# Start-up of the attention phase: weight staging moved from the q buffer to the exponent buffer, and the per-head Wv/Wo products deferred into the first batch

A Trainium2 kernel in raw Bass, reviewed for correctness before it was run.

## The reference

~~~python
import numpy as np
import jax
import jax.numpy as jnp
def _softmax(x, axis=-1):
    return jax.nn.softmax(x, axis=axis)
def _gelu(x):
    return jax.nn.gelu(x, approximate=True)
def _silu(x):
    return jax.nn.silu(x)
def _sigmoid(x):
    return jax.nn.sigmoid(x)
def _layernorm(x, axis=-1, eps=1e-05):
    m = jnp.mean(x, axis=axis, keepdims=True)
    v = jnp.var(x, axis=axis, keepdims=True)
    return (x - m) / jnp.sqrt(v + eps)
def _scatter_add(tgt, idx, src, axis=0):
    return tgt.at[idx].add(src)
def _segment_sum(src, seg, n):
    return jax.ops.segment_sum(src, seg, n)
kernel_name = 'mk_xattn_ffn_d1_seqx_r4_0ca18f'
def setup_inputs(seed: int=0):
    np.random.seed(seed)
    _w = jnp.asarray
    def _rec_inputs():
        import jax
        import jax.numpy as jnp
        _rk = jax.random.key(seed)
        x = -0.0003929 + 0.9999 * jax.random.normal(jax.random.fold_in(_rk, 1), (16, 128, 1024), jnp.float32)
        _lenS = 128 - jax.random.randint(jax.random.fold_in(_rk, 7), (16,), 0, max(1, 128 // 4) + 1, jnp.int32)
        _lenS2 = 128 - jax.random.randint(jax.random.fold_in(_rk, 8), (16,), 0, max(1, 128 // 4) + 1, jnp.int32)
        _ctx_4096P = jax.random.normal(jax.random.fold_in(_rk, 11), (16, 16, 1024), jnp.float32)
        _ctx_4096c = jax.random.dirichlet(jax.random.fold_in(_rk, 511), 0.3 * jnp.ones((16,), jnp.float32), (16, 128))
        _ctx_4096t = jnp.einsum('bsk,bkd->bsd', _ctx_4096c, _ctx_4096P)
        _ctx_4096t = _ctx_4096t * jax.lax.rsqrt(jnp.mean(jnp.square(_ctx_4096t)) + 1e-12) * 0.953939
        ctx_4096 = 2.81802e-05 + 1.00001 * (_ctx_4096t + 0.3 * jax.random.normal(jax.random.fold_in(_rk, 611), (16, 128, 1024), jnp.float32))
        return (x, ctx_4096)
    x, ctx_4096 = _rec_inputs()
    def _L0_xattn_setup():
        import jax, jax.numpy as jnp
        import numpy as np
        DIM = 128
        HEADS = 8
        DIM_HEAD = 64
        HIDDEN = HEADS * DIM_HEAD
        SCALE = DIM_HEAD ** (-0.5)
        key = jax.random.key(seed)
        ks = jax.random.split(key, 9)
        b, n = (8, 1024)
        std = 1.0 / np.sqrt(DIM)
        return {'q': jax.random.normal(ks[0], (b, DIM, n), jnp.float32), 'k': jax.random.normal(ks[1], (b, DIM, n), jnp.float32), 'v': jax.random.normal(ks[2], (b, DIM, n), jnp.float32), 'Wq': jax.random.normal(ks[3], (HIDDEN, DIM), jnp.float32) * std, 'Wk': jax.random.normal(ks[4], (HIDDEN, DIM), jnp.float32) * std, 'Wv': jax.random.normal(ks[5], (HIDDEN, DIM), jnp.float32) * std, 'Wo': jax.random.normal(ks[6], (DIM, HIDDEN), jnp.float32) * (1.0 / np.sqrt(HIDDEN)), 'bo': jax.random.normal(ks[7], (DIM,), jnp.float32) * 0.01, 'g': jnp.ones((1, DIM, 1), jnp.float32)}
    _L0_xattn_all = _L0_xattn_setup()
    _L0_xattn_in = {k: v for k, v in _L0_xattn_all.items() if k in ('Wq', 'Wk', 'Wv', 'Wo', 'bo', 'g')}
    del _L0_xattn_all
    def _L0_ffn_setup():
        import jax, jax.numpy as jnp
        import numpy as np
        HID, BOT, RDIM, NSLOT, K, VB = (1024, 64, 48, 256, 8, 64)
        TAU_LOW, TAU_HIGH, EARLY_EXIT = (0.5, 2.0, 0.05)
        def _uncertainty(h, Wu1, bu1, Wu2, bu2):
            var = jnp.var(h, axis=-1)
            log_var = jnp.log1p(var)
            norm_var = log_var / (jnp.mean(log_var) + 1e-06)
            learned = (jax.nn.gelu(h @ Wu1.T + bu1) @ Wu2.T + bu2)[..., 0]
            return jnp.clip(norm_var * 0.5 + jax.nn.sigmoid(learned) * 2.5, 0.0, 5.0)
        key = jax.random.key(seed)
        ks = jax.random.split(key, 12)
        B, S = (2, 512)
        return {'hidden_states': jax.random.normal(ks[0], (B, S, HID), dtype=jnp.float32), 'Wq': jax.random.normal(ks[1], (BOT, HID), dtype=jnp.float32) / np.sqrt(HID), 'Wr': jax.random.normal(ks[2], (RDIM, BOT), dtype=jnp.float32) / np.sqrt(BOT), 'aux_keys': jax.random.normal(ks[3], (NSLOT, BOT), dtype=jnp.float32) * 0.01, 'aux_values': jax.random.normal(ks[4], (NSLOT, HID), dtype=jnp.float32) * 0.02, 'Wvd': jax.random.normal(ks[5], (VB, HID), dtype=jnp.float32) * 0.1 / np.sqrt(HID), 'Wvu': jax.random.normal(ks[6], (HID, VB), dtype=jnp.float32) * 0.1 / np.sqrt(VB), 'Wu1': jax.random.normal(ks[7], (HID // 4, HID), dtype=jnp.float32) / np.sqrt(HID), 'bu1': jnp.zeros((HID // 4,), dtype=jnp.float32), 'Wu2': jax.random.normal(ks[8], (1, HID // 4), dtype=jnp.float32) * 0.01, 'bu2': jnp.zeros((1,), dtype=jnp.float32), 'gate_w1': jnp.float32(0.5), 'gate_bias': jnp.float32(-1.0), 'log_rel': jnp.zeros((NSLOT,), dtype=jnp.float32)}
    _L0_ffn_all = _L0_ffn_setup()
    _L0_ffn_in = {k: v for k, v in _L0_ffn_all.items() if k in ('Wq', 'Wr', 'aux_keys', 'aux_values', 'Wvd', 'Wvu', 'Wu1', 'bu1', 'Wu2', 'bu2', 'gate_w1', 'gate_bias', 'log_rel')}
    del _L0_ffn_all
    return {'x': x, 'ctx_4096': ctx_4096, 'L0_xattn_Wq': _L0_xattn_in['Wq'], 'L0_xattn_Wk': _L0_xattn_in['Wk'], 'L0_xattn_Wv': _L0_xattn_in['Wv'], 'L0_xattn_Wo': _L0_xattn_in['Wo'], 'L0_xattn_bo': _L0_xattn_in['bo'], 'L0_xattn_g': _L0_xattn_in['g'], 'L0_ffn_Wq': _L0_ffn_in['Wq'], 'L0_ffn_Wr': _L0_ffn_in['Wr'], 'L0_ffn_aux_keys': _L0_ffn_in['aux_keys'], 'L0_ffn_aux_values': _L0_ffn_in['aux_values'], 'L0_ffn_Wvd': _L0_ffn_in['Wvd'], 'L0_ffn_Wvu': _L0_ffn_in['Wvu'], 'L0_ffn_Wu1': _L0_ffn_in['Wu1'], 'L0_ffn_bu1': _L0_ffn_in['bu1'], 'L0_ffn_Wu2': _L0_ffn_in['Wu2'], 'L0_ffn_bu2': _L0_ffn_in['bu2'], 'L0_ffn_gate_w1': _L0_ffn_in['gate_w1'], 'L0_ffn_gate_bias': _L0_ffn_in['gate_bias'], 'L0_ffn_log_rel': _L0_ffn_in['log_rel']}
def reference(x, ctx_4096, L0_xattn_Wq, L0_xattn_Wk, L0_xattn_Wv, L0_xattn_Wo, L0_xattn_bo, L0_xattn_g, L0_ffn_Wq, L0_ffn_Wr, L0_ffn_aux_keys, L0_ffn_aux_values, L0_ffn_Wvd, L0_ffn_Wvu, L0_ffn_Wu1, L0_ffn_bu1, L0_ffn_Wu2, L0_ffn_bu2, L0_ffn_gate_w1, L0_ffn_gate_bias, L0_ffn_log_rel):
    import jax
    import jax.numpy as jnp
    def _L0_xattn_ref(q, k, v, Wq, Wk, Wv, Wo, bo, g):
        import jax, jax.numpy as jnp
        import numpy as np
        DIM = 128
        HEADS = 8
        DIM_HEAD = 64
        HIDDEN = HEADS * DIM_HEAD
        SCALE = DIM_HEAD ** (-0.5)
        b = q.shape[0]
        qh = jnp.einsum('bcn,oc->bon', q, Wq).reshape(b, HEADS, DIM_HEAD, -1)
        kh = jnp.einsum('bcn,oc->bon', k, Wk).reshape(b, HEADS, DIM_HEAD, -1)
        vh = jnp.einsum('bcn,oc->bon', v, Wv).reshape(b, HEADS, DIM_HEAD, -1)
        qh = jax.nn.softmax(qh, axis=-2) * SCALE
        kh = jax.nn.softmax(kh, axis=-1)
        context = jnp.einsum('bhdn,bhen->bhde', kh, vh)
        out = jnp.einsum('bhde,bhdn->bhen', context, qh)
        out = out.reshape(b, HIDDEN, -1)
        out = jnp.einsum('bcn,oc->bon', out, Wo) + bo[None, :, None]
        norm = jnp.maximum(jnp.sqrt(jnp.sum(out * out, axis=1, keepdims=True)), 1e-12)
        return out / norm * g * np.sqrt(DIM)
    def _L0_ffn_ref(hidden_states, Wq, Wr, aux_keys, aux_values, Wvd, Wvu, Wu1, bu1, Wu2, bu2, gate_w1, gate_bias, log_rel):
        import jax, jax.numpy as jnp
        import numpy as np
        HID, BOT, RDIM, NSLOT, K, VB = (1024, 64, 48, 256, 8, 64)
        TAU_LOW, TAU_HIGH, EARLY_EXIT = (0.5, 2.0, 0.05)
        def _uncertainty(h, Wu1, bu1, Wu2, bu2):
            var = jnp.var(h, axis=-1)
            log_var = jnp.log1p(var)
            norm_var = log_var / (jnp.mean(log_var) + 1e-06)
            learned = (jax.nn.gelu(h @ Wu1.T + bu1) @ Wu2.T + bu2)[..., 0]
            return jnp.clip(norm_var * 0.5 + jax.nn.sigmoid(learned) * 2.5, 0.0, 5.0)
        query = hidden_states @ Wq.T
        rq = query @ Wr.T
        rk = aux_keys @ Wr.T
        router_scores = jnp.einsum('bsr,nr->bsn', rq, rk) / np.sqrt(RDIM) + log_rel
        top_scores, top_idx = jax.lax.top_k(router_scores, K)
        sel_keys = aux_keys[top_idx]
        attn = jnp.einsum('bsd,bskd->bsk', query, sel_keys) / np.sqrt(BOT) + log_rel[top_idx]
        w = jax.nn.softmax(attn, axis=-1)
        sel_vals = aux_values[top_idx]
        aux_out = jnp.einsum('bsk,bskh->bsh', w, sel_vals)
        aux_out = aux_out @ Wvd.T @ Wvu.T
        u = _uncertainty(hidden_states, Wu1, bu1, Wu2, bu2)
        u_norm = jnp.clip((u - TAU_LOW) / (TAU_HIGH - TAU_LOW), 0.0, 1.0)
        gate = jax.nn.sigmoid(gate_w1 * u_norm + gate_bias)
        gate = jnp.where(gate < EARLY_EXIT, 0.0, gate)
        return hidden_states + gate[..., None] * aux_out
    x = x + _L0_xattn_ref(_layernorm(x, axis=-1), ctx_4096, ctx_4096, L0_xattn_Wq, L0_xattn_Wk, L0_xattn_Wv, L0_xattn_Wo, L0_xattn_bo, L0_xattn_g)
    x = x + _L0_ffn_ref(_layernorm(x, axis=-1), L0_ffn_Wq, L0_ffn_Wr, L0_ffn_aux_keys, L0_ffn_aux_values, L0_ffn_Wvd, L0_ffn_Wvu, L0_ffn_Wu1, L0_ffn_bu1, L0_ffn_Wu2, L0_ffn_bu2, L0_ffn_gate_w1, L0_ffn_gate_bias, L0_ffn_log_rel)
    return x
_drawn_inputs = setup_inputs
def setup_inputs(seed=0):
    import zlib
    import numpy as np
    out = dict(_drawn_inputs(seed))
    spreads = {'L0_xattn_g': (1.0, 0.2), 'L0_ffn_bu1': (0.0, 2.0), 'L0_ffn_log_rel': (0.0, 2.0)}
    factors = {'L0_ffn_Wq': 64.0,
     'L0_ffn_Wr': 64.0,
     'L0_ffn_aux_keys': 63.089,
     'L0_ffn_aux_values': 62.484,
     'L0_ffn_Wvd': 62.958,
     'L0_ffn_Wvu': 62.297,
     'L0_ffn_Wu1': 64.0,
     'L0_ffn_Wu2': 64.0}
    for name, (base, spread) in spreads.items():
        noise = np.random.default_rng([zlib.crc32(name.encode()), seed]).standard_normal(out[name].shape)
        drawn = base * np.exp(spread * noise) if base else spread * noise
        out[name] = jnp.asarray(drawn.astype(out[name].dtype))
    for name, factor in factors.items():
        out[name] = (out[name] * factor).astype(out[name].dtype)
    return out
~~~

## The kernel before

This version passed the check below.

Parts that the change does not touch are left out, as marked.

~~~python
import concourse.bass as bass
from concourse import mybir
from contextlib import ExitStack
F32 = mybir.dt.float32
F32R = mybir.dt.float32r
ALU = mybir.AluOpType
ACT = mybir.ActivationFunctionType
AX = mybir.AxisListType.X
P = 128
B = 16
C = 128
N = 1024
H, DH = 8, 64
HD = H * DH
T = HD // P
DL = DH // T
J = N // P
HALF = N // 2
LN_EPS = 1e-5
NORM_FLOOR = 1e-24
BOT, RDIM, NSLOT, TOPK, VB = 64, 48, 256, 8, 64
UH = N // 4
G = 4
GT = G * C
NEG = -3.0e38
TAU_LOW, TAU_HIGH, EARLY_EXIT = 0.5, 2.0, 0.05
def wait(engine, sem, value):
    if isinstance(value, int) and value <= 0:
        return
    engine.wait_ge(sem, value)
def place(h):
    return (h % 2) * (H // 2) + h // 2
def attention_ffn_kernel(nc, x, ctx_4096, L0_xattn_Wq, L0_xattn_Wk, L0_xattn_Wv, L0_xattn_Wo, L0_xattn_bo,
# ... lines 34 to 37 left out
    with ctx:
        def sb(name, shape, dt=F32, scope=ctx):
            return scope.enter_context(nc.sbuf_tensor(name, shape, dt))
        def sem(name):
            return ctx.enter_context(nc.semaphore(name))
        X = sb("x_all", [P, B, N])
# ... lines 44 to 48 left out
        def ps(name, shape):
            return ctx.enter_context(nc.psum_tensor(name, shape, F32))
        slot = [ps("slot0", [P, N]), ps("slot1", [P, N])]
        bcast = ps("bcast", [P, N])
        work = ps("work", [P, N])
        bank6, bank7 = work[:, 0:HALF], work[:, HALF:N]
        bank_q, bank_g = bcast[:, 0:HALF], bcast[:, HALF:N]
        NS = 1
        k_slot = [slot[0], slot[1], slot[1], slot[1]]
# ... lines 58 to 62 left out
        ctx_lo = sb("ctx_lo", [P, N], F32R, att)
        WqT = [sb(f"WqT{s}", [P, HD], F32R, att) for s in ("_hi", "_lo")]
        WkT = [sb(f"WkT{s}", [P, HD], F32R, att) for s in ("_hi", "_lo")]
        ctx_in = sb("ctx_in", [P, N], scope=att)
        qred = sb("qred", [P, N], scope=att)
        qsb = sb("qsb", [P, T, N], scope=att)
        ek = sb("ek", [P, 2, N], scope=att)
        ekT = sb("ekT", [P, J, HD], scope=att)
        ctxT = sb("ctxT", [P, J, C], scope=att)
        qtot = sb("qtot", [P, N], scope=att)
        eq = sb("eq", [P, T, N], scope=att)
        U = sb("U", [P, H, C], scope=att)
        g_sb = sb("g_sb", [P, HD], scope=att)
        m_sb = sb("m_sb", [P, HD], scope=att)
        mt_sb = sb("mt_sb", [P, T, C], scope=att)
        o_sb = sb("o_sb", [P, N], scope=att)
        r_sb = sb("r_sb", [P, N], scope=att)
        sq_sb = sb("sq_sb", [P, N], scope=att)
        t_sb = sb("t_sb", [P, N], scope=att)
        l2c = sb("l2c", [P, J], scope=att)
        rn = sb("rn", [P, J], scope=att)
        rn_hl = sb("rn_hl", [P, 2 * J * H], F32R, att)
        rnT = sb("rnT", [P, P], F32R, att)
        sel_q = sb("sel_q", [P, J, P], F32R, att)
        same_head = sb("same_head", [P, P], scope=att)
        qm = sb("qm", [P, J * H], scope=att)
        qm_hl = sb("qm_hl", [P, 2 * J * H], F32R, att)
        qmT = sb("qmT", [P, P], F32R, att)
        nkm = sb("nkm", [P, T], scope=att)
        ksum = sb("ksum", [P, T], scope=att)
        krec = sb("krec", [P, T], scope=att)
        kscale = sb("kscale", [P, T], scope=att)
        st1 = sb("st1", [P, 12], scope=att)
        st2 = sb("st2", [P, 12], scope=att)
        mv1 = sb("mv1", [P, 2], scope=att)
        mv2 = sb("mv2", [P, 2], scope=att)
        ve = sb("ve", [P, 1], scope=att)
        rstd = sb("rstd", [P, 1], scope=att)
        nb = sb("nb", [P, 1], scope=att)
        bo = sb("bo", [P, 1], scope=att)
        g_in = sb("g_in", [P, 1], scope=att)
        gs = sb("gs", [P, 1], scope=att)
        Wq_in = qsb[:, 0, 0:HD].rearrange("p (t c) -> p t c", t=T)
        Wk_in = qsb[:, 0, HD:N].rearrange("p (t c) -> p t c", t=T)
        Wv_in = qsb[:, 1, 0:HD].rearrange("p (t c) -> p t c", t=T)
        Wo_in = qsb[:, 1, HD:N]
        WoT = qsb[:, 2, 0:HD].rearrange("p (t c) -> p t c", t=T)
        selq_in = eq[:, 0, :].rearrange("p (j q) -> p j q", j=J)
        att.close()
        ffn = ExitStack()
        Wu1_in = sb("Wu1_in", [P, UH // P, N], scope=ffn)
        Wqv_in = sb("Wqv_in", [P, N], scope=ffn)
        values_in = sb("values_in", [P, NSLOT // P, N], scope=ffn)
        Wvu_in = sb("Wvu_in", [P, J, VB], scope=ffn)
        keys_in = sb("keys_in", [P, NSLOT // P, BOT], scope=ffn)
        Wr_in = sb("Wr_in", [RDIM, BOT], scope=ffn)
        bu1 = sb("bu1", [P, UH], scope=ffn)
        Wu2 = sb("Wu2", [P, UH], scope=ffn)
        bu2 = sb("bu2", [P, 1], scope=ffn)
        gate_w = sb("gate_w", [P, 1], scope=ffn)
        gate_b = sb("gate_b", [P, 1], scope=ffn)
        WuqT = [sb(f"WuqT{s}", [P, J, UH + BOT], F32R, ffn) for s in ("_hi", "_lo")]
        WvdT = sb("WvdT", [P, J, VB], scope=ffn)
        valuesT = sb("valuesT", [P, J, NSLOT], scope=ffn)
        WvuT = sb("WvuT", [P, N], scope=ffn)
        WrT = sb("WrT", [BOT, RDIM], scope=ffn)
        keysT = sb("keysT", [BOT, NSLOT], scope=ffn)
        rkT = sb("rkT", [RDIM, NSLOT], scope=ffn)
        VV = sb("VV", [P, NSLOT // P, P], scope=ffn)
        scoreB = sb("scoreB", [P, 2 * NSLOT], scope=ffn)
        half3 = sb("half3", [P, 3], scope=ffn)
        hbuf = sb("hbuf", [P, 2, N], scope=ffn)
        q_rows = sb("q_rows", [P, 2, P], scope=ffn)
        ve2 = sb("ve2", [P, B], scope=ffn)
        rstd2 = sb("rstd2", [P, B, 1], scope=ffn)
        nb2 = sb("nb2", [P, B, 1], scope=ffn)
        varh = sb("varh", [P, B], scope=ffn)
        logv = sb("logv", [P, B], scope=ffn)
        logsum = sb("logsum", [P, 1], scope=ffn)
        logmean = sb("logmean", [P, 1], scope=ffn)
        logrec = sb("logrec", [P, 1], scope=ffn)
        normv = sb("normv", [P, B], scope=ffn)
        hT = [sb(f"hT{s}", [P, 2, J, C], F32R, ffn) for s in ("_hi", "_lo")]
        units = sb("units", [P, 2, UH], scope=ffn)
        query = sb("query", [P, B, C], scope=ffn)
        q_now = sb("q_now", [P, 2, C], scope=ffn)
        learned = sb("learned", [P, B, 1], scope=ffn)
        top8 = sb("top8", [P, 2, TOPK], scope=ffn)
        replaced = sb("replaced", [P, NSLOT], scope=ffn)
# ... lines 152 to 170 left out
        consts = sem("consts")
        setup_T = sem("setup_T")
        setup_w = sem("setup_w")
        setup_u = sem("setup_u")
        u_done = sem("u_done")
        wo_copied = sem("wo_copied")
        x_split = sem("x_split")
        x_norm = sem("x_norm")
# ... lines 179 to 300 left out
        ATT_DMAS, FFN_DMAS = 6, 12
# ... lines 302 to 305 left out
        def _(sp):
# ... lines 307 to 314 left out
            sp.dma_start(ident[:, :], identity).then_inc(proj_in, 16)
            for src, dst in ((L0_xattn_Wq, Wq_in), (L0_xattn_Wk, Wk_in)):
                sp.dma_start(dst, src.rearrange("(t p) c -> p t c", p=P)).then_inc(proj_in, 16)
            sp.dma_start(Wo_in, L0_xattn_Wo).then_inc(weights_in, 16)
            sp.dma_start(Wv_in, L0_xattn_Wv.rearrange("(t p) c -> p t c", p=P)).then_inc(weights_in, 16)
            sp.dma_start(selq_in, select_q).then_inc(weights_in, 16)
            sp.dma_start(same_head[:, :], head_ones).then_inc(weights_in, 16)
# ... lines 322 to 324 left out
                load(b)
            sp.wait_ge(q_prod, 4 * B)
            sp.wait_ge(k_prod, 4 * B)
            for src, dst in (
                (L0_ffn_Wu1.rearrange("(s p) n -> p s n", p=P), Wu1_in[:, :, :]),
                (L0_ffn_Wq, Wqv_in[0:BOT, :]),
                (L0_ffn_Wvd, Wqv_in[BOT:P, :]),
                (L0_ffn_aux_values.rearrange("(s p) n -> p s n", p=P), values_in[:, :, :]),
                (L0_ffn_Wvu.rearrange("(j p) v -> p j v", p=P), Wvu_in[:, :, :]),
                (L0_ffn_aux_keys.rearrange("(s p) d -> p s d", p=P), keys_in[:, :, :]),
                (L0_ffn_Wr, Wr_in[:, :]),
                (L0_ffn_bu1.broadcast_to([P, UH]), bu1[:, :]),
                (L0_ffn_Wu2.broadcast_to([P, UH]), Wu2[:, :]),
                (L0_ffn_bu2.broadcast_to([P, 1]), bu2[:, :]),
                (L0_ffn_gate_w1.broadcast_to([P, 1]), gate_w[:, :]),
                (L0_ffn_gate_bias.broadcast_to([P, 1]), gate_b[:, :]),
            ):
                sp.dma_start(dst, src).then_inc(ffn_in, 16)
            sp.wait_ge(ffn_zeros, 1)
            for n in range(2):
                sp.dma_start(scoreB[BOT:BOT + 1, n * NSLOT:(n + 1) * NSLOT], L0_ffn_log_rel).then_inc(log_rel_in, 16)
            def store(b, k):
                wait_apart(sp, out_stored, 16 * b)
                wait_apart(sp, y_ready, b + 1)
                sp.dma_start(out[b], y_out[:, k % 2, :]).then_inc(out_stored, 16)
            store(0, 0)
            store(1, 1)
            with sp.Fori(1, B // 2) as g:
                for k in range(2):
                    store(2 * g + k, k)
            sp.wait_ge(out_stored, 16 * B)
        @block.tensor
        def _(pe):
            pe.wait_ge(proj_in, 16 * 3)
            for dst, src in ((bank6, Wq_in), (bank7, Wk_in)):
                for t in range(T):
                    last = nc.tensor.transpose(dst[:, t * P:(t + 1) * P], src[:, t, :], ident[:, :])
                last.then_inc(setup_T, 1)
            pe.wait_ge(weights_in, 16 * ATT_DMAS)
            for t in range(T):
                last = nc.tensor.transpose(slot[1][:, t * P:(t + 1) * P], Wo_in[:, t * P:(t + 1) * P], ident[:, :])
            last.then_inc(setup_T, 1)
            pe.wait_ge(wo_copied, 1)
            for h in range(H):
                r = DH * (h % 2)
                last = nc.tensor.matmul(bcast[:, place(h) * C:(place(h) + 1) * C], Wv_in[r:r + DH, h // 2, :],
                                        WoT[r:r + DH, h // 2, :], start=True, stop=True)
            last.then_inc(setup_u, 1)
            pe.wait_ge(setup_w, 4)
            def product(dst, lhs, rhs):
                nc.tensor.matmul(dst, lhs[0], rhs[0], start=True, stop=False)
                nc.tensor.matmul(dst, lhs[1], rhs[0], start=False, stop=False)
                return nc.tensor.matmul(dst, lhs[0], rhs[1], start=False, stop=True)
            def q_tile(b, t):
                for n in range(2):
                    cols = slice(n * HALF, (n + 1) * HALF)
                    last = product(slot[t % 2][:, cols], [w[:, t * P:(t + 1) * P] for w in WqT],
                                   [xn_hi[:, cols], xn_lo[:, cols]])
                last.then_inc(q_prod, 1)
            def k_tile(b, t):
                for n in range(2):
                    cols = slice(n * HALF, (n + 1) * HALF)
                    last = product(k_slot[t][:, cols], [w[:, t * P:(t + 1) * P] for w in WkT],
                                   [ctx_hi[:, cols], ctx_lo[:, cols]])
                last.then_inc(k_prod, 1)
            def blocks_T(src, done):
                for j in range(J):
                    last = nc.tensor.transpose(work[:, j * P:(j + 1) * P], src[:, j * P:(j + 1) * P], ident[:, :])
                    if j % 4 == 3:
                        last.then_inc(done, 1)
            def k_transpose(b, t):
                pe.wait_ge(k_exp, 4 * b + t + 1)
                if t:
                    pe.wait_ge(ekT_front, 4 * b + t)
                    pe.wait_ge(ekT_back, 4 * b + t)
                else:
                    pe.wait_ge(ctxT_front, b + 1)
                    pe.wait_ge(ctxT_back, b + 1)
                blocks_T(ek[:, t % 2, :], k_T)
            def ctx_transpose(b):
                wait(pe, r_done, 2 * b)
                blocks_T(ctx_in, ctxT_prod)
            def q_max_T(b, n):
                if n == 0:
                    pe.wait_ge(u_done, 1)
                    pe.wait_ge(qmax_step, 3 * (b + 1))
                    wait(pe, t_scaled, 2 * (b - 1))
                else:
                    pe.wait_ge(qm_done, 2 * b + 1)
                for j in range(4):
                    last = nc.tensor.transpose(bank_q[:, j * P:(j + 1) * P],
                                               qred[:, n * HALF + j * P:n * HALF + (j + 1) * P], ident[:, :])
# ... lines 417 to 420 left out
            def q_shift_spread(b, n):
                if n == 0:
                    pe.wait_ge(qmT_copied, b + 1)
                else:
                    pe.wait_ge(q_sub, 2 * b + 1)
                for j in range(4):
# ... lines 427 to 429 left out
            def q_denominator(b, n):
                pe.wait_ge(qsum_step, 6 * b + 3 * (n + 1))
                if n == 0:
                    pe.wait_ge(q_sub, 2 * (b + 1))
                else:
                    pe.wait_ge(ekT_back, 4 * (b + 1))
                nc.tensor.matmul((bank_q, bank7)[n], same_head[:, :], qtot[:, n * HALF:(n + 1) * HALF], start=True,
# ... lines 437 to 441 left out
            def norm_spread(b, n):
                if n == 0:
                    pe.wait_ge(rnT_copied, b + 1)
                else:
                    pe.wait_ge(t_scaled, 2 * b + 1)
                for j in range(4):
# ... lines 448 to 459 left out
            def m_product(b):
# ... lines 461 to 463 left out
                for h in range(H):
                    last = nc.tensor.matmul(mv[:, :, h, :], U[:, place(h), :], gv[:, :, h, :], start=True, stop=True)
                last.then_inc(m_prod, 1)
            def m_transpose(b):
                pe.wait_ge(m_copied, b + 1)
                for t in range(T):
                    last = nc.tensor.transpose(bank_g[:, t * P:(t + 1) * P], m_sb[:, t * P:(t + 1) * P], ident[:, :])
                last.then_inc(mt_T, 1)
            def out_half(b, n, slot_free):
                if slot_free is not None:
                    pe.wait_ge(k_exp, slot_free)
                pe.wait_ge(q_mul, 2 * b + n + 1)
                pe.wait_ge(mt_copied, b + 1)
                cols = slice(n * HALF, (n + 1) * HALF)
                for t in range(T):
                    last = nc.tensor.matmul(slot[0][:, cols], mt_sb[:, t, :], eq[:, t, cols],
                                            start=(t == 0), stop=(t == T - 1))
                last.then_inc(out_prod, 1)
            def square_sums(b):
                pe.wait_ge(o_squared, 2 * (b + 1))
                for j in range(J):
                    last = nc.tensor.matmul(slot[0][:, j:j + 1], sq_sb[:, j * P:(j + 1) * P],
                                            ones[:, 0:1], start=True, stop=True)
                last.then_inc(ss_prod, 1)
            def body(b, lag):
                p = b - 1
                pe.wait_ge(x_split, b + 1)
                wait(pe, k_exp, 4 * b - 3)
                wait(pe, l2_clamped, b - 1)
                q_tile(b, 0)
                if lag:
                    q_denominator(p, 0)
                    k_transpose(p, 3)
                wait(pe, k_exp, 4 * b)
                q_tile(b, 1)
                if lag:
                    g_tile(p, 3)
                if lag > 1:
                    norm_turn(p - 1, 2 * p + 1)
                pe.wait_ge(q_evac, 4 * b + 1)
                q_tile(b, 2)
                if lag > 1:
                    norm_spread(p - 1, 0)
                if lag:
                    q_denominator(p, 1)
                    m_product(p)
                if lag > 1:
                    norm_spread(p - 1, 1)
                pe.wait_ge(q_evac, 4 * b + 2)
                q_tile(b, 3)
                pe.wait_ge(ctx_hi_done, b + 1)
                pe.wait_ge(ctx_lo_done, b + 1)
                pe.wait_ge(q_evac, 4 * b + 3)
                k_tile(b, 0)
                if lag:
                    m_transpose(p)
                ctx_transpose(b)
                pe.wait_ge(q_evac, 4 * b + 4)
                k_tile(b, 1)
                q_max_T(b, 0)
                k_transpose(b, 0)
                if lag:
                    out_half(p, 0, 4 * b + 1)
                q_max_T(b, 1)
                g_tile(b, 0)
                pe.wait_ge(k_exp, 4 * b + 2)
                k_tile(b, 2)
                k_transpose(b, 1)
                q_max_turn(b)
                if lag:
                    out_half(p, 1, None)
                q_shift_spread(b, 0)
                pe.wait_ge(k_exp, 4 * b + 3)
                k_tile(b, 3)
                k_transpose(b, 2)
                if lag:
                    square_sums(p)
                g_tile(b, 1)
                q_shift_spread(b, 1)
                g_tile(b, 2)
            body(0, 0)
            body(1, 1)
            body(2, 2)
            with pe.Fori(3, B) as b:
                body(b, 2)
            def wide_T(src, n, done):
                for j in range(4 * n, 4 * n + 4):
                    for s in range(2):
                        last = nc.tensor.transpose((slot[1], work)[n][:, (j % 4) * UH + s * P:(j % 4) * UH + (s + 1) * P],
# ... lines 553 to 615 left out
            def hidden_products(b, k):
# ... lines 617 to 620 left out
                for j in range(J):
                    for n, (a, c) in enumerate(((0, 0), (1, 0), (0, 1))):
                        last = nc.tensor.matmul(bcast[:, k * HALF:k * HALF + UH + BOT], hT[a][:, k, j, :],
                                                WuqT[c][:, j, :], start=(j == 0 and n == 0),
                                                stop=(j == J - 1 and n == 2))
# ... lines 626 to 654 left out
            def w_transpose(b, k):
                pe.wait_ge(w_done, b + 1)
                wait(pe, wT_copied, b)
                for s in range(NSLOT // P):
                    last = nc.tensor.transpose(bcast[:, s * C:(s + 1) * C], w_sb[:, k, s * P:(s + 1) * P],
                                               ident[:, :])
                last.then_inc(w_T, 1)
            def z_product(b):
                pe.wait_ge(wT_copied, b + 1)
                wait(pe, z_copied, b)
                for s in range(NSLOT // P):
                    last = nc.tensor.matmul(bcast[:, HALF:HALF + C], VV[:, s, :], wT[:, s, :],
                                            start=(s == 0), stop=(s == NSLOT // P - 1))
                last.then_inc(z_prod, 1)
# ... lines 669 to 700 left out
        def _(act):
# ... lines 702 to 716 left out
            def q_copy(b, t):
                act.wait_ge(q_prod, 4 * b + t + 1)
                wait(act, q_exp, 2 * b)
                nc.scalar.copy(qsb[:, t, :], slot[t % 2][:, :]).then_inc(q_evac, 1)
            def k_exponential(b, t):
                act.wait_ge(k_max, 4 * b + t + 1)
# ... lines 723 to 748 left out
            def q_exponential(b, n):
                cols = slice(n * HALF, (n + 1) * HALF)
                act.wait_ge(q_sub, 2 * b + n + 1)
                wait(act, out_prod, 2 * b)
                nc.scalar.activation(eq[:, :, cols], qsb[:, :, cols], ACT.Exp).then_inc(q_exp, 1)
            def g_copy(p):
                act.wait_ge(g_prod, 4 * (p + 1))
                wait(act, m_prod, p)
                nc.scalar.copy(g_sb[:, :], bank_g).then_inc(g_copied, 1)
            def m_copy(p):
                act.wait_ge(m_prod, p + 1)
                wait(act, mt_T, p)
                nc.scalar.copy(m_sb[:, :], bank_g).then_inc(m_copied, 1)
            def body(b, lag, more):
                p = b - 1
                if lag:
                    k_front(p, 3)
                    k_back(p, 3)
                q_copy(b, 0)
                q_copy(b, 1)
                if lag:
                    g_copy(p)
                q_copy(b, 2)
                if lag:
                    m_copy(p)
                q_copy(b, 3)
                ctx_front(b)
                k_exponential(b, 0)
                k_front(b, 0)
                k_exponential(b, 1)
                if lag:
                    out_copy(p, 0)
                if more:
                    x_layernorm(b + 1)
                k_front(b, 1)
                k_exponential(b, 2)
                if lag:
                    out_copy(p, 1)
                q_exponential(b, 0)
                k_front(b, 2)
                k_exponential(b, 3)
                if more:
                    ctx_high(b + 1)
                q_exponential(b, 1)
            x_layernorm(0)
            ctx_high(0)
            act.wait_ge(setup_T, 3)
            act.wait_ge(setup_u, 1)
            act.wait_ge(weights_in, 16 * ATT_DMAS)
            body(0, 0, True)
            body(1, 1, True)
            body(2, 2, True)
            with act.Fori(3, B - 1) as b:
                body(b, 2, True)
            body(B - 1, 2, False)
            def wu1_high(n):
                act.wait_ge(wu1_T, n + 1)
                nc.scalar.copy(WuqT[0][:, 4 * n:4 * n + 4, 0:UH],
                               (slot[1], work)[n][:, :].rearrange("p (j u) -> p j u", u=UH)).then_inc(wu1_hi, 1)
            def values_copy(n):
                act.wait_ge(val_T, n + 1)
                nc.scalar.copy(valuesT[:, 4 * n:4 * n + 4, :].rearrange("p j u -> p (j u)"),
                               (slot[1], work)[n][:, :]).then_inc(val_copied, 1)
            z = B - 1
            k_front(z, 3)
            k_back(z, 3)
            g_copy(z)
            m_copy(z)
            wu1_high(0)
            out_copy(z, 0)
            wu1_high(1)
            out_copy(z, 1)
            act.wait_ge(wqv_T, 1)
            nc.scalar.copy(WuqT[0][:, :, UH:UH + BOT],
                           slot[1][:, :].rearrange("p (j d) -> p j d", j=J)[:, :, 0:BOT]).then_inc(wq_hi, 1)
            values_copy(0)
            values_copy(1)
            act.wait_ge(wvu_T, 1)
            nc.scalar.copy(WvuT[0:VB, :], slot[0][0:VB, :]).then_inc(wvu_copied, 1)
            def h_scale(b, k, part=2):
                act.wait_ge(nb2_done, part)
                wait(act, h_T, b - 1)
                wait(act, y_done, b - 1)
                nc.scalar.activation(hbuf[:, k, :], X[:, b, :], ACT.Identity, bias=nb2[:, b, :],
                                     scale=rstd2[:, b, :]).then_inc(h_done, 1)
            def hT_high(b, k):
                act.wait_ge(h_T, b + 1)
                wait(act, units_prod, b - 1)
                nc.scalar.copy(hT[0][:, k, :, :], slot[k][:, :].rearrange("p (j c) -> p j c", j=J)).then_inc(hT_hi_done, 1)
            def unit_gelu(b, k):
# ... lines 839 to 875 left out
            def wT_copy(b):
                act.wait_ge(w_T, b + 1)
                wait(act, z_prod, b)
                nc.scalar.copy(wT[:, :, :].rearrange("p s c -> p (s c)"), bcast[:, 0:NSLOT]).then_inc(wT_copied, 1)
            def zT_copy(b, k):
                act.wait_ge(z_prod, b + 1)
                wait(act, f_prod, b - 1)
                nc.scalar.copy(zT[:, k, :], bcast[:, HALF:HALF + C]).then_inc(z_copied, 1)
            def value_step(b, k, old=True, new=True, after=True):
                if new and after:
# ... lines 886 to 909 left out
        def _(pool):
# ... lines 911 to 933 left out
            def q_scale(p, n):
                pool.wait_ge(r_done, 2 * p + n + 1)
                cols = slice(n * HALF, (n + 1) * HALF)
                nc.gpsimd.tensor_tensor(eq[:, :, cols], eq[:, :, cols],
                                        r_sb[:, cols].unsqueeze(1).broadcast_to([P, T, HALF]),
                                        ALU.mult).then_inc(q_mul, 1)
# ... lines 940 to 946 left out
            def q_sums(b, n):
                wait(pool, q_sum, 2 * b)
                cols = slice(n * HALF, (n + 1) * HALF)
                e = [eq[:, t, cols] for t in range(T)]
                r = qtot[:, cols]
                chain(qsum_step, 6 * b + 3 * n, [
# ... lines 953 to 1013 left out
        def _(dve):
            V = nc.vector
# ... lines 1016 to 1028 left out
            def k_reciprocals(p):
# ... lines 1030 to 1032 left out
                wait(dve, mt_copied, p)
                V.tensor_scalar_mul(kscale[:, :], krec[:, :], float(DH) ** -0.5).then_inc(kscale_done, 1)
            def mt_scale(p):
                dve.wait_ge(mt_T, p + 1)
# ... lines 1037 to 1040 left out
            def q_tile_max(b, s):
                q = [qsb[:, t, :] for t in range(T)]
                if s == 0:
                    wait(dve, qmax_T, 2 * b)
                else:
                    dve.wait_ge(qmax_step, 3 * b + s)
                dve.wait_ge(q_evac, 4 * b + 2 + s)
                V.tensor_tensor(qred[:, :], q[0] if s == 0 else qred[:, :], q[s + 1], ALU.max).then_inc(qmax_step, 1)
            def k_maximum(b, t):
                dve.wait_ge(k_prod, 4 * b + t + 1)
# ... lines 1051 to 1076 left out
                V.tensor_copy(qmT[:, :], bank_q[:, 0:P]).then_inc(qmT_copied, 1)
            def q_shift(b, n):
                cols = slice(n * HALF, (n + 1) * HALF)
                dve.wait_ge(qshift, 2 * b + n + 1)
                V.tensor_tensor(qsb[:, :, cols], qsb[:, :, cols],
                                bank_q.unsqueeze(1).broadcast_to([P, T, HALF]), ALU.subtract).then_inc(q_sub, 1)
            def q_reciprocal(p, n):
                dve.wait_ge(q_sum, 2 * p + n + 1)
                wait(dve, q_mul, 2 * p)
                V.reciprocal(r_sb[:, n * HALF:(n + 1) * HALF], (bank_q, bank7)[n]).then_inc(r_done, 1)
            def norm_clamp(p):
                dve.wait_ge(ss_prod, p + 1)
                wait(dve, rn_pow, p)
                V.tensor_scalar_max(l2c[:, :], slot[0][:, 0:J], NORM_FLOOR).then_inc(l2_clamped, 1)
            def norm_parts(p):
                hi, lo = [rn_hl[:, s * J * H:(s + 1) * J * H].rearrange("p (j h) -> p j h", j=J) for s in (0, 1)]
                src = rn[:, :].unsqueeze(2).broadcast_to([P, J, H])
                dve.wait_ge(rn_pow, p + 1)
                wait(dve, rn_T, p)
                V.tensor_copy(hi, src).then_inc(rn_hi_done, 1)
                dve.wait_ge(rn_hi_done, p + 1)
                V.tensor_tensor(lo, src, hi.bitcast(F32), ALU.subtract).then_inc(rn_split, 1)
            def norm_turned(p):
                dve.wait_ge(rn_T, p + 1)
                wait(dve, rn_spread, 2 * p)
                V.tensor_copy(rnT[:, :], bank_q[:, 0:P]).then_inc(rnT_copied, 1)
            def norm_scale(p, n):
                cols = slice(n * HALF, (n + 1) * HALF)
                dve.wait_ge(rn_spread, 2 * p + n + 1)
                wait(dve, x1_done, p)
                V.scalar_tensor_tensor(t_sb[:, cols], o_sb[:, cols], gs[:, :], bank_q, ALU.mult,
                                       ALU.mult).then_inc(t_scaled, 1)
            def statistics(p):
                wait_apart(dve, x1_done, p + 1)
                for s in range(2):
                    V.bn_stats(st2[:, 6 * s:6 * s + 6], X[:, p, s * HALF:(s + 1) * HALF]).then_inc(stats2, 1)
                dve.wait_ge(stats2, 2 * (p + 1))
                wait_apart(dve, var2_done, 2 * p)
                V.bn_aggr(mv2[:, :], st2[:, :]).then_inc(mv2_done, 1)
                dve.wait_ge(mv2_done, p + 1)
                V.tensor_copy(mean2[:, p, :], mv2[:, 0:1]).then_inc(var2_done, 1)
                V.tensor_copy(var2[:, p, :], mv2[:, 1:2]).then_inc(var2_done, 1)
            def body(b, lag, more):
                p = b - 1
                if lag:
                    q_reciprocal(p, 0)
                    k_reciprocals(p)
                if lag > 1:
                    norm_parts(p - 1)
                    norm_turned(p - 1)
                q_tile_max(b, 0)
                if lag > 1:
                    norm_scale(p - 1, 0)
                if lag:
                    q_reciprocal(p, 1)
                q_tile_max(b, 1)
                if lag > 1:
                    norm_scale(p - 1, 1)
                k_maximum(b, 0)
                q_tile_max(b, 2)
                ctx_back(b)
                if lag:
                    mt_scale(p)
                k_maximum(b, 1)
                k_back(b, 0)
                q_block_max(b, 0)
                if more:
                    x_statistics(b + 1)
                q_block_max(b, 1)
                q_max_parts(b)
                if more:
                    x_bias(b + 1)
                k_maximum(b, 2)
                k_back(b, 1)
                q_max_turned(b)
                if lag > 1:
                    statistics(p - 1)
                q_shift(b, 0)
                if lag:
                    norm_clamp(p)
                k_maximum(b, 3)
                k_back(b, 2)
                q_shift(b, 1)
            x_statistics(0)
            x_bias(0)
            for n, (parts, src) in enumerate(((WqT, bank6), (WkT, bank7))):
                dve.wait_ge(setup_T, n + 1)
                hi, lo = [w[:, :].rearrange("p (t h d) -> p h t d", t=T, h=H) for w in parts]
                v = src.rearrange("p (h t d) -> p h t d", t=T, h=H)
                V.tensor_copy(hi, v).then_inc(setup_w, 1)
                dve.wait_ge(setup_w, 1 + 2 * n)
                V.tensor_tensor(lo, v, hi.bitcast(F32), ALU.subtract).then_inc(setup_w, 1)
            dve.wait_ge(setup_T, 3)
            V.tensor_copy(WoT, slot[1][:, 0:HD].rearrange("p (t c) -> p t c", t=T)).then_inc(wo_copied, 1)
            dve.wait_ge(weights_in, 16 * ATT_DMAS)
            V.tensor_scalar_mul(gs[:, :], g_in[:, :], float(C) ** 0.5)
            V.tensor_copy(sel_q[:, :, :], selq_in).then_inc(setup_w, 1)
            dve.wait_ge(setup_u, 1)
            V.tensor_copy(U[:, :, :].rearrange("p h c -> p (h c)"), bcast[:, :]).then_inc(u_done, 1)
            body(0, 0, True)
            body(1, 1, True)
            body(2, 2, True)
            with dve.Fori(3, B - 1) as b:
                body(b, 2, True)
            body(B - 1, 2, False)
            def scale_sum(n, batches):
                dve.wait_ge(var2_done, 2 * (B - 1 + n))
                V.tensor_scalar_add(ve2[:, batches], var2[:, batches, 0], LN_EPS).then_inc(ve2_done, 1)
            def scale_bias(n, batches):
                dve.wait_ge(rstd2_done, n + 1)
                V.scalar_tensor_tensor(nb2[:, batches, 0], mean2[:, batches, 0], -1.0, rstd2[:, batches, 0], ALU.mult,
                                       ALU.mult).then_inc(nb2_done, 1)
            def wu1_low(n):
                dve.wait_ge(wu1_hi, n + 1)
                hi, lo = [w[:, 4 * n:4 * n + 4, 0:UH] for w in WuqT]
                V.tensor_tensor(lo, (slot[1], work)[n][:, :].rearrange("p (j u) -> p j u", u=UH), hi.bitcast(F32),
                                ALU.subtract).then_inc(wu1_lo, 1)
            z = B - 1
            q_reciprocal(z, 0)
            k_reciprocals(z)
            norm_parts(z - 1)
            norm_turned(z - 1)
            norm_scale(z - 1, 0)
            q_reciprocal(z, 1)
            norm_scale(z - 1, 1)
            mt_scale(z)
            wu1_low(0)
            statistics(z - 1)
            scale_sum(0, slice(0, B - 1))
            wu1_low(1)
            norm_clamp(z)
            dve.wait_ge(wq_hi, 1)
            both = slot[1][:, :].rearrange("p (j d) -> p j d", j=J)
            V.tensor_tensor(WuqT[1][:, :, UH:UH + BOT], both[:, :, 0:BOT], WuqT[0][:, :, UH:UH + BOT].bitcast(F32),
                            ALU.subtract).then_inc(wq_lo, 1)
            V.tensor_copy(WvdT[:, :, :], both[:, :, BOT:P]).then_inc(wvd_copied, 1)
            dve.wait_ge(key_T, 1)
            V.tensor_copy(keysT[:, :], bank6[0:BOT, 0:NSLOT]).then_inc(key_copied, 1)
            V.tensor_copy(WrT[:, :], bank6[0:BOT, NSLOT:NSLOT + RDIM]).then_inc(key_copied, 1)
            norm_parts(z)
            norm_turned(z)
# ... lines 1218 to 1238 left out
            def unit_bias(b, k):
                dve.wait_ge(units_prod, b + 1)
                wait(dve, learned_done, b - 1)
                V.tensor_tensor(units[:, k, :], bcast[:, k * HALF:k * HALF + UH], bu1[:, :],
                                ALU.add).then_inc(units_biased, 1)
            def query_rows(b, k):
                wait(dve, q_T, b - 1)
                V.tensor_copy(q_rows[:, k, 0:BOT], bcast[:, k * HALF + UH:k * HALF + UH + BOT]).then_inc(q_copied, 1)
            def query_copy(b, k):
                dve.wait_ge(q_T, b + 1)
# ... lines 1249 to 1362 left out
INPUTS = ["x", "ctx_4096", "L0_xattn_Wq", "L0_xattn_Wk", "L0_xattn_Wv", "L0_xattn_Wo", "L0_xattn_bo", "L0_xattn_g",
# ... lines 1364 to 1372 left out
def kernel(**inputs):
# ... lines 1374 to 1378 left out
    aps = {n: nc.dram_tensor(n, a.shape, mybir.dt.from_np(a.dtype), kind="ExternalInput").ap()
           for n, a in arrays.items()}
    out = nc.dram_tensor("out", (B, C, N), F32, kind="ExternalOutput").ap()
# ... lines 1382 to 1385 left out
~~~

## The change

The change shortens the start of the attention phase. The raw weights and the transposed Wo are staged in `eq`, which is first written late in batch 0, instead of `qsb`, so the scalar engine can evacuate q tiles without waiting for the weight setup. The eight Wv/Wo products and the copy into `U` move into the first trip of `body`, where later trips run `m_product` and `q_reciprocal`. The tensor engine can then start the first q projection as soon as `WqT` and `WkT` are split.

~~~diff
--- before.py
+++ after.py
@@ -101,13 +101,13 @@
         nb = sb("nb", [P, 1], scope=att)
         bo = sb("bo", [P, 1], scope=att)
         g_in = sb("g_in", [P, 1], scope=att)
         gs = sb("gs", [P, 1], scope=att)
-        Wq_in = qsb[:, 0, 0:HD].rearrange("p (t c) -> p t c", t=T)
-        Wk_in = qsb[:, 0, HD:N].rearrange("p (t c) -> p t c", t=T)
-        Wv_in = qsb[:, 1, 0:HD].rearrange("p (t c) -> p t c", t=T)
-        Wo_in = qsb[:, 1, HD:N]
-        WoT = qsb[:, 2, 0:HD].rearrange("p (t c) -> p t c", t=T)
+        Wq_in = eq[:, 1, 0:HD].rearrange("p (t c) -> p t c", t=T)
+        Wk_in = eq[:, 1, HD:N].rearrange("p (t c) -> p t c", t=T)
+        Wv_in = eq[:, 2, 0:HD].rearrange("p (t c) -> p t c", t=T)
+        Wo_in = eq[:, 2, HD:N]
+        WoT = eq[:, 3, 0:HD].rearrange("p (t c) -> p t c", t=T)
         selq_in = eq[:, 0, :].rearrange("p (j q) -> p j q", j=J)
         att.close()
         ffn = ExitStack()
         Wu1_in = sb("Wu1_in", [P, UH // P, N], scope=ffn)
@@ -363,15 +363,16 @@
             pe.wait_ge(weights_in, 16 * ATT_DMAS)
             for t in range(T):
                 last = nc.tensor.transpose(slot[1][:, t * P:(t + 1) * P], Wo_in[:, t * P:(t + 1) * P], ident[:, :])
             last.then_inc(setup_T, 1)
-            pe.wait_ge(wo_copied, 1)
-            for h in range(H):
-                r = DH * (h % 2)
-                last = nc.tensor.matmul(bcast[:, place(h) * C:(place(h) + 1) * C], Wv_in[r:r + DH, h // 2, :],
-                                        WoT[r:r + DH, h // 2, :], start=True, stop=True)
-            last.then_inc(setup_u, 1)
             pe.wait_ge(setup_w, 4)
+            def head_products():
+                pe.wait_ge(wo_copied, 1)
+                for h in range(H):
+                    r = DH * (h % 2)
+                    last = nc.tensor.matmul(bcast[:, place(h) * C:(place(h) + 1) * C], Wv_in[r:r + DH, h // 2, :],
+                                            WoT[r:r + DH, h // 2, :], start=True, stop=True)
+                last.then_inc(setup_u, 1)
             def product(dst, lhs, rhs):
                 nc.tensor.matmul(dst, lhs[0], rhs[0], start=True, stop=False)
                 nc.tensor.matmul(dst, lhs[1], rhs[0], start=False, stop=False)
                 return nc.tensor.matmul(dst, lhs[0], rhs[1], start=False, stop=True)
@@ -506,8 +507,10 @@
                     norm_spread(p - 1, 0)
                 if lag:
                     q_denominator(p, 1)
                     m_product(p)
+                else:
+                    head_products()
                 if lag > 1:
                     norm_spread(p - 1, 1)
                 pe.wait_ge(q_evac, 4 * b + 2)
                 q_tile(b, 3)
@@ -791,10 +794,8 @@
                     ctx_high(b + 1)
                 q_exponential(b, 1)
             x_layernorm(0)
             ctx_high(0)
-            act.wait_ge(setup_T, 3)
-            act.wait_ge(setup_u, 1)
             act.wait_ge(weights_in, 16 * ATT_DMAS)
             body(0, 0, True)
             body(1, 1, True)
             body(2, 2, True)
@@ -1115,8 +1116,11 @@
                 V.bn_aggr(mv2[:, :], st2[:, :]).then_inc(mv2_done, 1)
                 dve.wait_ge(mv2_done, p + 1)
                 V.tensor_copy(mean2[:, p, :], mv2[:, 0:1]).then_inc(var2_done, 1)
                 V.tensor_copy(var2[:, p, :], mv2[:, 1:2]).then_inc(var2_done, 1)
+            def head_copy():
+                dve.wait_ge(setup_u, 1)
+                V.tensor_copy(U[:, :, :].rearrange("p h c -> p (h c)"), bcast[:, :]).then_inc(u_done, 1)
             def body(b, lag, more):
                 p = b - 1
                 if lag:
                     q_reciprocal(p, 0)
@@ -1128,8 +1132,10 @@
                 if lag > 1:
                     norm_scale(p - 1, 0)
                 if lag:
                     q_reciprocal(p, 1)
+                else:
+                    head_copy()
                 q_tile_max(b, 1)
                 if lag > 1:
                     norm_scale(p - 1, 1)
                 k_maximum(b, 0)
@@ -1170,10 +1176,8 @@
             V.tensor_copy(WoT, slot[1][:, 0:HD].rearrange("p (t c) -> p t c", t=T)).then_inc(wo_copied, 1)
             dve.wait_ge(weights_in, 16 * ATT_DMAS)
             V.tensor_scalar_mul(gs[:, :], g_in[:, :], float(C) ** 0.5)
             V.tensor_copy(sel_q[:, :, :], selq_in).then_inc(setup_w, 1)
-            dve.wait_ge(setup_u, 1)
-            V.tensor_copy(U[:, :, :].rearrange("p h c -> p (h c)"), bcast[:, :]).then_inc(u_done, 1)
             body(0, 0, True)
             body(1, 1, True)
             body(2, 2, True)
             with dve.Fori(3, B - 1) as b:
~~~

## The check

The check is the build for the chip, then a run in the instruction-level simulator with its race detector on. The run must end, and the outputs must be finite and agree with the reference within bounds. The ways it can end:

A. it passes
B. a data race: two accesses to the same memory (SBUF, PSUM or DRAM) that nothing orders, a PSUM bank conflict among them
C. a semaphore race: a wait that different increments can meet, or an increment or clear that is not ordered with a wait and can change what the wait sees
D. deadlock or hang: instructions wait on each other for ever, whether the build finds the cycle, the simulator stops, or the run times out
E. NaN or inf turns up in an output or on the way
F. wrong values: finite, but they differ from the reference by more than the check allows
G. a read of memory that was never written or still holds another tile's data, or an access out of bounds
H. the build refuses the kernel: no space, an operand or instruction that the hardware rules do not allow, or a check of the builder such as low-precision accumulation
I. the chip stops the program with an error

## The review, before the run

**Staging in `eq`.** `Wq_in`, `Wk_in`, `Wv_in`, `Wo_in` and `WoT` now occupy tiles 1 to 3, with `selq_in` still in tile 0. The slices do not overlap.

The first overwrite is `q_exponential(0, 0)`, behind `act.wait_ge(q_sub, ...)`. `q_sub` comes from the DVE's `q_shift`, which waits for `qshift` from the PE's `q_shift_spread(0, 0)`. That PE work follows `head_products` in program order. The DVE has also already passed `head_copy` and its `setup_u` wait. All staging reads, and the DVE's write of `WoT`, are therefore ordered before the overwrite. Safe.

**`qsb`.** Nothing is staged there any more, so `q_copy(0, t)` needs neither of the removed ACT waits. Safe.

**`bcast` (banks 4 and 5).** `head_products` writes it, and `head_copy` reads it after `setup_u`. The next writer, `q_max_T(0, 0)`, still has `pe.wait_ge(u_done, 1)`. `g_tile(0, 0)` comes later still. Safe.

**`U` and `sel_q`.** `m_product(0)` runs in `body(1)`, after the PE has passed `u_done`. The DVE's `sel_q` copy also precedes `u_done`. Safe.

**Work banks 6 and 7.** `pe.wait_ge(setup_w, 4)` covers both splits that read them. Safe.

**Deadlock.** `q_tile(0, 2)` needs `q_evac` 1, and `head_products` needs `wo_copied`, which the DVE gives before its body. `q_tile_max(0, 0)` needs `q_evac` 2, which ACT reaches from `q_prod` 2. `head_copy` then needs `setup_u`. There is no cycle. Both helpers run only when `lag` is 0, so once each; `setup_u` and `u_done` still reach 1.

**`slot[1]`, the place that deserves the least trust.** During setup the PE transposes Wo into `slot[1][:, 0:512]` and gives `setup_T` 3. The DVE reads those columns in `V.tensor_copy(WoT, slot[1][:, 0:HD]...)` and gives `wo_copied`.

In the old code `pe.wait_ge(wo_copied, 1)` stood before all of `body`, so it also protected `slot[1]` against its next writer. Now that wait sits inside `head_products`, after `q_tile(0, 2)`.

The next PE writer of `slot[1]` is `q_tile(0, 1)`, through `slot[t % 2]`. Its first half writes columns 0 to 511, exactly the Wo region. The PE waits between the Wo transposes and that write are:

- `setup_w >= 4`. The increments are hi and lo for WqT (1, 2), then hi and lo for WkT (3, 4). The `WoT` copy comes after the fourth, and `sel_q` gives the fifth. The value 4 says nothing about the `WoT` copy.
- `x_split >= 1`. This belongs to the layernorm path. The DVE's share, `x_statistics(0)` and `x_bias(0)`, precedes the setup copies, and no visible DVE step after the `WoT` copy feeds it. The split itself is in lines not shown.
- `wait(pe, k_exp, 4 * b - 3)`, `wait(pe, l2_clamped, b - 1)` and `wait(pe, k_exp, 4 * b)`. For b = 0 the values are -3, -1 and 0, and `wait` returns without emitting anything.

So nothing visible orders the DVE's read of `slot[1][:, 0:512]` before the PE's overwrite. ACT's dropped `setup_T`/`setup_u` waits do not restore the order either, since `q_tile(0, 1)` has no wait on `q_evac`.

By timing the copy probably wins. A 512-column fp32 PSUM copy is about 0.66 µs, and `q_tile(0, 0)` issues six 512-column matmuls first. Values would likely be right, but that is luck and not order. The Trainium skill's PSUM page makes a TensorE write concurrent with a VectorE read of one bank and quadrant a collision, so a semaphore is required. A race detector that follows semaphores should report it.

**Numerics and shapes.** The products, operands and partition bases are unchanged. `Wv_in` and `WoT` keep their base partitions 0 and 64.

Chances: A 13, B 80, C 2, D 1, E 1, F 1, G 1, H 1, I 0.

Forecast: B

## The result

The version failed with a data race.

~~~text
PsumBankConflict: PSUM bank conflict (core 0): PE WRITE(slot1) and the earlier DVE READ(slot1) both use PSUM bank 2, partitions 0-31, and nothing orders them: the earlier instruction is DVE instruction #10 and engine PE is only synchronized with DVE instructions through #9. Two engines may not access one 2048-byte PSUM bank within the same 32-partition quadrant at the same time, reads included and whether or not their bytes overlap (here partitions 0-127 on DVE and 0-127 on PE): the bank is one single-ported RAM per partition and the hardware does not arbitrate. On trn2 the NEFF runs to completion and NRT reports TRAINIUM_NC_ERROR_TYPE_PSUM_COLLISION (NRT_EXEC_COMPLETED_WITH_ERR, code 1004), a colliding read can return corrupted data and a colliding Activation or DVE write is mostly dropped; measured for every pairing of a PE write, an Activation read or write and a DVE read or write in one block, clean across quadrants and across banks. Order the two with a semaphore wait, or put them on different banks. (neuron-cc's scheduler fences such pairs, in a pass concourse does not run; Tile serializes the accesses to each PSUM bank.)
Prior Instruction I-2616 : DVE TensorCopy wait:S[setup_T]>=3 out=[dt.float32@eq_set+3072:[[4096, 128], [1, 512]]] in=[dt.float32@slot1_set:[[1024, 128], [1, 512]]]  update:S[wo_copied]++1
Current Instruction I-184 :  PE Matmult out=[dt.float32@slot1_set:[[1024, 128], [1, 512]]] in=[dt.float32r@xn_hi_set:[[1024, 128], [1, 512]], dt.float32r@WqT_hi_set+128:[[512, 128], [1, 128]]] start_tensor_calc=True stop_tensor_calc=False tile_size=(128, 128) tile_position=(0, 0) 
~~~

## The repair

A later version passed the same check. Against the failing version:

~~~diff
--- before.py
+++ after.py
@@ -356,19 +356,19 @@
         @block.tensor
         def _(pe):
             pe.wait_ge(proj_in, 16 * 3)
             for dst, src in ((bank6, Wq_in), (bank7, Wk_in)):
                 for t in range(T):
                     last = nc.tensor.transpose(dst[:, t * P:(t + 1) * P], src[:, t, :], ident[:, :])
                 last.then_inc(setup_T, 1)
             pe.wait_ge(weights_in, 16 * ATT_DMAS)
             for t in range(T):
-                last = nc.tensor.transpose(slot[1][:, t * P:(t + 1) * P], Wo_in[:, t * P:(t + 1) * P], ident[:, :])
+                last = nc.tensor.transpose(bank_q[:, t * P:(t + 1) * P], Wo_in[:, t * P:(t + 1) * P], ident[:, :])
             last.then_inc(setup_T, 1)
             pe.wait_ge(setup_w, 4)
             def head_products():
                 pe.wait_ge(wo_copied, 1)
                 for h in range(H):
                     r = DH * (h % 2)
                     last = nc.tensor.matmul(bcast[:, place(h) * C:(place(h) + 1) * C], Wv_in[r:r + DH, h // 2, :],
                                             WoT[r:r + DH, h // 2, :], start=True, stop=True)
                 last.then_inc(setup_u, 1)
@@ -1167,19 +1167,19 @@
             x_bias(0)
             for n, (parts, src) in enumerate(((WqT, bank6), (WkT, bank7))):
                 dve.wait_ge(setup_T, n + 1)
                 hi, lo = [w[:, :].rearrange("p (t h d) -> p h t d", t=T, h=H) for w in parts]
                 v = src.rearrange("p (h t d) -> p h t d", t=T, h=H)
                 V.tensor_copy(hi, v).then_inc(setup_w, 1)
                 dve.wait_ge(setup_w, 1 + 2 * n)
                 V.tensor_tensor(lo, v, hi.bitcast(F32), ALU.subtract).then_inc(setup_w, 1)
             dve.wait_ge(setup_T, 3)
-            V.tensor_copy(WoT, slot[1][:, 0:HD].rearrange("p (t c) -> p t c", t=T)).then_inc(wo_copied, 1)
+            V.tensor_copy(WoT, bank_q.rearrange("p (t c) -> p t c", t=T)).then_inc(wo_copied, 1)
             dve.wait_ge(weights_in, 16 * ATT_DMAS)
             V.tensor_scalar_mul(gs[:, :], g_in[:, :], float(C) ** 0.5)
             V.tensor_copy(sel_q[:, :, :], selq_in).then_inc(setup_w, 1)
             body(0, 0, True)
             body(1, 1, True)
             body(2, 2, True)
             with dve.Fori(3, B - 1) as b:
                 body(b, 2, True)
             body(B - 1, 2, False)
~~~

## Which parts matter

Each of these was run through the same check:

- only the part of the repair at lines 365 to 365 (from `last = nc.tensor.transpose(slot[1][:, t * P:(t + 1) * P], Wo_in[:, t *`) of the failing version: read memory that it had not written, or went out of bounds ("RuntimeError: Attempt to read data for psum tensor slot1 (id: 2) accessed memory that's uninitialized")
- only the part of the repair at lines 1176 to 1176 (from `V.tensor_copy(WoT, slot[1][:, 0:HD].rearrange("p (t c) -> p t c", t=T)`) of the failing version: read memory that it had not written, or went out of bounds ("RuntimeError: Attempt to read data for psum tensor bcast (id: 3) accessed memory that's uninitialized")

## Why

**The fault.** One wait had two jobs, and it was moved for only one of them. In the old code the PE ran these lines in order: the Wo transposes into `slot[1]`, `pe.wait_ge(wo_copied, 1)`, the head products, `pe.wait_ge(setup_w, 4)`, then `body`. The `wo_copied` wait told the products that `WoT` was ready. It also told every later writer of `slot[1]` that the DVE had finished reading the transposed Wo there.

After the change, the wait is the first line of `head_products`. In `body(0, 0)` the call stands behind `q_tile(b, 2)`, and so behind `q_tile(b, 1)`, which writes `slot[t % 2]`, that is `slot[1]`.

**How the message arises.** The prior instruction is `V.tensor_copy(WoT, slot[1][:, 0:HD]...)`. It waits for `setup_T` 3, writes `eq` from element 3072 (3 × 1024, tile 3) and raises `wo_copied`. The current instruction reads `WqT_hi_set+128` and writes the first 512 columns of `slot1` with the start flag set. That is the first matmul of a `q_tile` with t = 1 and n = 0. In PE code order the first such tile after the Wo transposes is the one in `body(0, 0)`.

`slot[0]` takes banks 0 and 1, so columns 0 to 511 of `slot[1]` are bank 2. Both instructions cover partitions 0 to 127.

The last PE wait before that matmul whose DVE increments stand in the visible lines is `setup_w` at 4. The fourth increment comes from the lo split of `WkT`, the DVE instruction directly before the `WoT` copy. This fits "only synchronized with DVE instructions through #9" with the copy as #10. The three `wait` calls in that stretch have values -3, -1 and 0 for b = 0 and emit nothing. The lines behind `x_split` are left out, but the message shows that this wait did not cover #10 either.

**The repair.** It moves the Wo transposes and the DVE's read to `bank_q`, the first half of `bcast`, which is bank 4. The next PE writer of `bcast` is `head_products`, and its first line is `pe.wait_ge(wo_copied, 1)`. The wait again stands before the write that it must hold back. `slot[1]` is no longer used in setup, so `q_tile(0, 1)` has no reader to wait for. This is a cure and not a silencing: the two accesses now lie in different banks, and the reuse of bank 4 is ordered by a semaphore.

**The parts.** Both lines are needed. With the transpose alone moved, the DVE reads `slot1`, which nothing has written. With the copy alone moved, it reads `bcast`, which nothing has written.

The rest of the change stays in the passing version: the staging in `eq`, `head_copy`, and the dropped ACT waits. None of it is at fault. The dropped ACT waits did not guard `slot[1]` against the PE, because `q_tile(0, 1)` waits for nothing that ACT does after them.

Another repair would be to leave the bank alone and put `pe.wait_ge(wo_copied, 1)` before `q_tile(0, 1)`; not run. It would make `q_tile(0, 1)` and the PE work after it wait for the copy.

The evidence does not settle whether the two accesses would overlap in time, or whether any output would have come out wrong.

## On a chip

Yes, if the matmul's write overlaps the copy's read in time: by the Trainium skill's PSUM page, a TensorE write and a VectorE read of one bank and quadrant at once end the run with status 1004, and the read can return wrong data, which here would go into `WoT` and from there into `U`. Whether the two overlap depends on timing, which no run shown settles.

## The review in hindsight

The forecast of B was right, and it named the pair that the tool reported: the DVE's `WoT` copy out of `slot[1]` and the first half of `q_tile(0, 1)`.

The deciding step was to ask what else the moved `pe.wait_ge(wo_copied, 1)` had protected, and then to list every PE wait between the Wo transposes and the next write of `slot[1]`. Counting `setup_w` increment by increment showed that 4 is reached one DVE instruction before the copy. Putting b = 0 into the `wait` values showed that three of the waits vanish. The tool's "through #9" against "#10" agrees with that count.

The review left one place open, the `x_split` path in lines not shown, and said so; the message closes it. Its estimate that the copy "probably wins" by timing remains unconfirmed, and the review rightly did not count it as order. No real flaw.

## What to carry to other kernels

When a wait is moved later, list every buffer whose reuse it guarded, not only the data that its new neighbours consume. For each such buffer, find the next writer, on whichever engine it runs, and check that some wait before it covers the last reader. Count a threshold such as `setup_w >= 4` increment by increment, and do not count as order a wait that emits nothing because its value is zero or less on the first trip. When scratch is moved to another PSUM bank instead, move producer and consumer together: in the runs above, either one alone read memory that had never been written.
